# A change to a kernel

A Trainium2 kernel in raw Bass. Each change is traced through the code before it is run; then its result is given, and at the end why.

## The inputs

From the reference program:

~~~python
kernel_name = 'mk_metaformer_d2_conv_nchw768_r4_e2e7c2'
~~~

The reference program's inputs, by name, type and shape:

~~~text
x: float32 [16, 192, 16, 16]
L0_conv_Wg: float32 [16, 192, 192]
L0_conv_bg: float32 [16, 192]
L0_ffn_gate_w: float32 [192, 8]
L0_ffn_w_up: float32 [8, 192, 768]
L0_ffn_b_up: float32 [8, 768]
L0_ffn_w_down: float32 [8, 768, 192]
L0_ffn_b_down: float32 [8, 192]
L1_conv_Wq: float32 [192, 192]
L1_conv_Wk: float32 [192, 192]
L1_conv_Wv: float32 [192, 192]
L1_conv_Wb: float32 [192, 12]
L1_conv_Wo: float32 [192, 192]
L1_ffn_Wg: float32 [192, 8]
L1_ffn_W1: float32 [8, 192, 768]
L1_ffn_b1: float32 [8, 768]
L1_ffn_W2: float32 [8, 768, 192]
L1_ffn_b2: float32 [8, 192]
~~~

## The kernel

This version passes the check below. Parts that the changes do not touch are left out, as marked.

~~~python
from contextlib import ExitStack
import concourse.bass as bass
from concourse import mybir
F32 = mybir.dt.float32
I32 = mybir.dt.int32
U32 = mybir.dt.uint32
ALU = mybir.AluOpType
ACT = mybir.ActivationFunctionType
AX_X = mybir.AxisListType.X
P = 128
def spread(ap, axis, n):
    wide = ap.unsqueeze(axis)
    shape = list(wide.shape)
    shape[axis] = n
    return wide.broadcast_to(shape)
def repeat(eng, trips, body):
    body(0)
# ... lines 18 to 23 stand in the diff
    return not isinstance(i, int)
class Order:
    def __init__(self, eng, sem):
        self.eng, self.sem, self.base, self.k, self.it, self.per = eng, sem, 0, 0, 0, 0
    def mark(self, ins):
        ins.then_inc(self.sem, 1)
        self.k += 1
        return ins
    def wait(self):
        self.eng.wait_ge(self.sem, self.it * self.per + (self.base + self.k))
    def trip(self, i, per):
        self.it, self.per, self.k = i, per, 0
    def end_trip(self):
        assert self.k == self.per, f"the body leaves {self.k} marks"
    def leave(self, trips):
        self.base, self.k, self.it, self.per = self.base + self.per * trips, 0, 0, 0
def metaformer(nc, x, conv_w, conv_b, moe_args, delta_args, out, stages=9):
    B, C, H, W = x.shape
    L = H * W
    T = B * L
    NT = T // P
    CK = C // 2
    NG = conv_w.shape[0]
    GS = 4
    E = moe_args[0][0].shape[1]
    FF = moe_args[0][1].shape[2]
    FK = FF // P
    FH = FF // 2
    SLOT_TILES = 2 * NT + E
# ... lines 53 to 55 left out
    with ExitStack() as top:
        def sb(name, shape, dt=F32, ctx=top):
            return ctx.enter_context(nc.sbuf_tensor(name, shape, dt))
        def ps(name, shape, dt=F32, ctx=top):
            return ctx.enter_context(nc.psum_tensor(name, shape, dt))
        def sem(name):
            return top.enter_context(nc.semaphore(name))
# ... lines 63 to 66 left out
        res = sb("res", [P, NT, C])
        ident = sb("ident", [P, P])
        ones = sb("ones", [P, P])
        before = sb("before", [P, P])
# ... lines 71 to 74 left out
        lane_no = sb("lane_no", [P, 1])
        eps = {e: sb(f"eps{n}", [P, 1]) for n, e in enumerate((1e-5, 1e-6))}
        mu_var = sb("mu_var", [P, NT, 2])
        rstd = sb("rstd", [P, NT])
        bn = sb("bn", [P, GS, 6])
        aggr = sb("aggr", [P, GS, 2])
        fence = sb("fence", [P, 1])
        const_pool = sem("const_pool")
        with ExitStack() as c, nc.Block() as block:
            iota_i = sb("iota_i", [P, P], I32, c)
            @block.gpsimd
            def _(pool):
# ... lines 87 to 95 left out
                order.mark(pool.affine_select(out=ident[:], in_=ident[:], compare_op=ALU.not_equal, fill=1.0,
                                              base=0, pattern=[[-1, P]], channel_multiplier=1))
                order.mark(pool.affine_select(out=before[:], in_=before[:], compare_op=ALU.is_gt, fill=0.0,
                                              base=0, pattern=[[1, P]], channel_multiplier=-1))
                for dst, n, step, mult in ((expert_no, E, 1, 0), (tile_no, LISTED, 1, 0), (lane_no, 1, 0, 1)):
                    order.mark(pool.iota(iota_i[:, 0:n], pattern=[[step, n]], base=0, channel_multiplier=mult))
# ... lines 102 to 137 stand in the diff
            best = sb(nm("best"), [P, NT, 1], ctx=ctx)
            pick = sb(nm("pick"), [P, NT, 2, E], ctx=ctx)
            rank = sb(nm("rank"), [P, NT, 2], ctx=ctx)
            prob = sb(nm("prob"), [P, NT, 2], ctx=ctx)
# ... lines 142 to 149 stand in the diff
                idx = sb(nm("idx"), [P, Q, 8], U32, ctx=rc)
                idf = sb(nm("idf"), [P, Q, 2], ctx=rc)
                taken = sb(nm("taken"), [P, Q, E], ctx=rc)
                carry = sb(nm("carry"), [P, Q + 1, E], ctx=rc)
# ... lines 154 to 160 stand in the diff
                tilesi = sb(nm("tilesi"), [P, E], I32, ctx=rc)
                tiles = sb(nm("tiles"), [P, E], ctx=rc)
                upto = sb(nm("upto"), [P, E], ctx=rc)
                base = sb(nm("base"), [P, E], ctx=rc)
                wide = sb(nm("wide"), [P, NT * 2, E], ctx=rc)
                past = sb(nm("past"), [P, LISTED, E], ctx=rc)
                skipped = sb(nm("skipped"), [P, LISTED, E], ctx=rc)
                lf = sb(nm("lf"), [P, 4, LISTED], ctx=rc)
# ... lines 169 to 182 stand in the diff
                        sp.dma_start(gate[:], gate_w.rearrange("(k c) e -> c k e", k=2)).then_inc(gate_in, 16)
# ... lines 184 to 216 stand in the diff
                        act.activation(ex[:], ex[:], ACT.Exp).then_inc(exp_done, 1)
# ... lines 218 to 225 stand in the diff
                                        pool.indirect_dma_start(
                                            expert_rows, bass.IndirectOffsetOnAxis(row[:, u, q, k:k + 1], 0),
                                            xn[:, u, q, :], None).then_inc(scattered[u], 16)
                        repeat(pool, TRIPS, body)
                        pool.wait_ge(pad_ready, 1)
# ... lines 231 to 258 stand in the diff
                                    order.mark(v.max(top8[:, q, :], lg[:, q, :]))
                                order.wait()
                                order.mark(v.tensor_copy(best[:, group, :], top8[:, :, 0:1]))
                                for q in range(Q):
                                    order.mark(v.max_index(idx[:, q, :], top8[:, q, :], lg[:, q, :]))
                                order.wait()
                                order.mark(v.tensor_copy(idf[:], idx[:, :, 0:2]))
                                order.wait()
                                chosen = pick[:, group, :, :]
                                order.mark(v.tensor_tensor(
# ... lines 269 to 275 stand in the diff
                                order.wait()
                                for q in range(Q):
                                    ins = v.tensor_tensor(carry[:, q + 1, :], carry[:, q, :], taken[:, q, :], ALU.add)
                                    ins.then_inc(carried, 1)
                                    v.wait_ge(carried, g * Q + (q + 1))
                                v.nop().then_inc(carry_ready, 1)
# ... lines 282 to 285 left out
                                order.wait()
                                order.mark(v.tensor_reduce(rank[:, group, :], mine[:], AX_X, ALU.add))
                                order.wait()
                                order.mark(v.scalar_tensor_tensor(rowf[:], idf[:], float(REGION), rank[:, group, :],
                                                                  ALU.mult, ALU.add))
                                order.wait()
# ... lines 292 to 298 stand in the diff
                            order.wait()
                        v.tensor_tensor(ex[:], logits[:], best[:].broadcast_to([P, NT, E]),
                                        ALU.subtract).then_inc(exp_in, 1)
# ... lines 302 to 328 left out
                        v.wait_ge(exp_done, 1)
                        step(v.tensor_reduce(den[:], ex[:], AX_X, ALU.add))
                        step(v.reciprocal(den[:], den[:]))
# ... lines 332 to 337 stand in the diff
                h = sb(nm("h"), [P, 2, FF], ctx=tc)
                hT = sb(nm("hT"), [P, 2, FK, P], ctx=tc)
# ... lines 340 to 349 left out
                TRIPS = SLOT_TILES // 2
                rows_of_tiles = expert_rows.rearrange("(t p) c -> t p c", p=P)
                out_tiles = slot_out.rearrange("(t p) c -> t p c", p=P)
                with nc.Block() as block:
                    @block.sync
                    def _(sp):
                        def load(tile, u):
                            r = sp.value_load(listed[0:1, 1, bass.ds(tile, 1)], min_val=0, max_val=E * REGION // P - 1)
                            sp.dma_start(xt[:, u, :], rows_of_tiles[bass.ds(r, 1), :, :].rearrange("t p c -> (t p) c")).then_inc(x_in[u], 16)
                        for u in range(2):
                            load(u, u)
                        def body(i):
                            for u in range(2):
                                sp.wait_ge(xT_psum, i * 2 + (u + 1))
                                load(i * 2 + (u + 2), u)
# ... lines 365 to 368 left out
                    def _(pe):
# ... lines 370 to 421 left out
                        def body(i):
                            for u in range(2):
                                turn(i * 2 + (u + 1), 1 - u)
                                hidden(i * 2 + (u + 1), 1 - u)
                        repeat(act, TRIPS, body)
                    @block.vector
                    def _(v):
# ... lines 429 to 443 left out
                    def _(pool):
                        def body(i):
                            for u in range(2):
                                pool.wait_ge(y_ready, i * 2 + (u + 1))
                                pool.dma_start(out_tiles[bass.ds(i * 2 + u, 1), :, :].rearrange("t p c -> (t p) c"), y[:, u, :]).then_inc(y_out[u], 16)
                        repeat(pool, TRIPS, body)
                        for u in range(2):
# ... lines 451 to 479 stand in the diff
                                v.scalar_tensor_tensor(one(res, i * 4 + u), got[:, u, 0, :], prob[:, at, 0], one(res, i * 4 + u),
                                                       ALU.mult, ALU.add).then_inc(half_added, 1)
# ... lines 482 to 488 stand in the diff
            D = C // NH
            K = 16
            HB = P // (L // K)
            HALVES = B // HB
            HT = NT // HALVES
# ... lines 494 to 500 stand in the diff
            area1 = sb("area1", [P, 2 * K * P * 2 // 2], ctx=ctx)
            tT = area1[0:CK, :].rearrange("c (k t) -> c k t", k=2)
# ... lines 503 to 509 left out
            wqT = sb("wqT", [CK, 2, P, X], ctx=ctx)
            AREA3 = max(4 * 8 * CK + 8 * C, 4 * HB * X + 8 * C + 4 * C + 16 * CK)
            area3 = sb("area3", [P, AREA3], ctx=ctx)
            k_blk = area3[0:CK, 0:4 * 8 * CK].rearrange("c (u k p m) -> c u k p m", u=2, k=2, p=8)
            kq_out = area3[:, 4 * 8 * CK:4 * 8 * CK + 8 * C].rearrange("p (u g c) -> p u g c", u=2, g=4)
            at = 0
# ... lines 516 to 530 left out
            bank = ps("bank", [P, 8, 512], ctx=ctx)
            kq_rows = dram("kq_rows", [HALVES, P // 4, P, C])
# ... lines 533 to 539 stand in the diff
            S = {s: sem(s) for s in names}
            yk_in = [sem(f"yk_in{u}") for u in range(2)]
            uo_out = [sem(f"uo_out{u}") for u in range(2)]
            kk_out = [sem(f"kk_out{u}_") for u in range(2)]
            heads_of = lambda ap: ap.rearrange("p (h d) -> p h d", d=D)
            heads = lambda ap: ap.rearrange("p t (h d) -> p t h d", d=D)
            with nc.Block() as block:
                @block.gpsimd
                def _(pool):
# ... lines 549 to 554 left out
                    pool.affine_select(out=blocks[:], in_=blocks[:], compare_op=ALU.is_ge, fill=0.0, base=D - 1,
                                       pattern=[[D, HC], [0, D]], channel_multiplier=-1).then_inc(S["d_blocks"], 1)
                    pool.wait_ge(S["d_blocks"], 1)
                    with pool.Fori(0, HALVES) as hb:
                        for c in range(16):
                            u = c % 2
# ... lines 561 to 566 stand in the diff
                @block.sync
                def _(sp):
# ... lines 569 to 575 left out
                    with sp.Fori(0, HALVES) as hb:
# ... lines 577 to 599 left out
                        def load(n, u):
                            for j in range(4):
                                sp.dma_start(yk[32 * j:32 * j + 32, u, :, :],
                                             chunk_in[j, bass.ds(n, 1), :, :, :].rearrange("o x b c -> (o x) b c")).then_inc(yk_in[u], 16)
# ... lines 604 to 626 left out
                def _(pe):
                    pe.wait_ge(S["d_weights"], 16 * 5)
                    with pe.Fori(0, HALVES) as hb:
# ... lines 630 to 649 left out
                        for t in range(K):
                            if t < 2:
                                pe.wait_ge(S["beta_copied"], hb * K + K)
                            else:
                                pe.wait_ge(S["kq_copied"], hb * K + (t - 1))
                            for x in range(2):
                                for k in range(2):
                                    lo = (1 - x) * C + k * CK
                                    last = pe.transpose(bank[0:CK, 6 + t % 2, (2 * x + k) * P:(2 * x + k + 1) * P], qkv[:, t, lo:lo + CK], ident[:])
# ... lines 659 to 666 stand in the diff
                            for g in range(2):
                                for j in range(4):
# ... lines 669 to 721 left out
                def _(act):
                    with act.Fori(0, HALVES) as hb:
# ... lines 724 to 752 left out
                        with act.Fori(0, NCH // 2) as i:
                            for u in range(2):
                                act.wait_ge(S["half_open"], hb + 1)
                                act.wait_ge(S["wq_free"], hb * (NCH + 2) + (i * 2 + (u + 1)))
                                act.activation(wq_n[:, u, :, :, :], wqT[:].rearrange("c k (b n) x -> c k b n x", n=NCH)[:, :, :, bass.ds(i * 2 + u, 1), :].rearrange("c k b o x -> c k b (o x)"),
                                               ACT.Copy).then_inc(S["wq_ready"], 1)
# ... lines 759 to 770 stand in the diff
                        v.wait_ge(S["half_open"], hb + 1)
                        for g in range(4):
# ... lines 773 to 793 left out
                        v.tensor_tensor(heads(qkv[:, :, 0:2 * C]), heads(qkv[:, :, 0:2 * C]), spread(ss[:], 3, D), ALU.mult).then_inc(S["norms"], 1)
                        v.wait_ge(S["gates"], hb + 1)
                        v.wait_ge(S["norms"], hb * 2 + 2)
                        order.mark(v.tensor_tensor(heads(z[:, :, 0, :]), heads(qkv[:, :, 2 * C:3 * C]), spread(beta[:], 3, D), ALU.mult))
                        order.mark(v.tensor_tensor(heads(z[:, :, 1, :]), heads(qkv[:, :, C:2 * C]), spread(beta[:], 3, D), ALU.mult))
                        for c in range(16):
                            u = c % 2
                            v.wait_ge(S["kq_copied"], hb * K + K)
# ... lines 802 to 810 stand in the diff
                            for f in range(2):
                                pr = tmp[:, 0:C * i].rearrange("p (h x j) -> p h x j", h=NH, x=D)
# ... lines 813 to 826 left out
                        def chunks(i):
                            for u in range(2):
# ... lines 829 to 831 left out
                                for s in range(2):
                                    at = slice(64 * s, 64 * s + 64)
# ... lines 834 to 853 left out
                        v.nop().then_inc(S["o_ready"], 1)
                        for j in range(HT):
                            v.wait_ge(S["y_psum_d"], hb * HT + (j + 1))
# ... lines 857 to 864 stand in the diff
                eng.dma_start(w1[0:CK, k, :, :], up[:, k * CK:(k + 1) * CK, :].rearrange("e c f -> c e f")).then_inc(done, 16)
            eng.dma_start(w1[CK:CK + 1, 0, :, :], b_up.rearrange("(o e) f -> o e f", o=1)).then_inc(done, 16)
            for k in range(FK):
                eng.dma_start(w2[:, k, :, :], down[:, k * P:(k + 1) * P, :].rearrange("e p d -> p e d")).then_inc(done, 16)
            eng.dma_start(b2[:].rearrange("p e c -> p (e c)"), b_down.rearrange("e d -> (e d)").partition_broadcast(P)).then_inc(done, 16)
        LOADS = 16 * (2 + 1 + FK + 1)
        with ExitStack() as m0:
            w1 = sb("w1_0", [CK + 1, 2, E, FF], ctx=m0)
            w2 = sb("w2_0", [P, FK, E, C], ctx=m0)
            b2 = sb("b2_0", [P, E, C], ctx=m0)
            w_in = sem("w_in0")
            with ExitStack() as a:
                xc = sb("xc", [CK, 2, T], ctx=a)
                xn = sb("xn", [CK, 2, T], ctx=a)
                BLK = 512
                NB = T // BLK
                GRP = 4
# ... lines 882 to 885 left out
                bias = sb("bias", [CK, 2, NG], ctx=a)
# ... lines 887 to 891 left out
                with ExitStack() as s1:
                    ps_mean = ps("ps_mean", [CK, GRP, BLK], ctx=s1)
                    ps_var = ps("ps_var", [CK, GRP, BLK], ctx=s1)
                    with nc.Block() as block:
                        @block.sync
                        def _(sp):
                            for b in range(0, B, 4):
                                for k in range(2):
                                    sp.dma_start(xc[:, k, b * L:(b + 4) * L].rearrange("c (b l) -> c b l", b=4),
                                                 x[b:b + 4, k * CK:(k + 1) * CK, :, :].rearrange("b c h w -> c b (h w)")).then_inc(x_in, 16)
                            with nc.allow_non_contiguous_dma("a small bias"):
                                for k in range(2):
                                    sp.dma_start(bias[:, k, :], conv_b[:, k * CK:(k + 1) * CK].rearrange("g c -> c g")).then_inc(bias_in, 16)
# ... lines 905 to 950 left out
                with ExitStack() as s2:
# ... lines 952 to 956 left out
                    with nc.Block() as block:
                        @block.sync
                        def _(sp):
                            def body(i):
                                for j in range(GS):
                                    u = j % 2
                                    if later(i) or j >= 2:
                                        sp.wait_ge(wT_psum, i * GS + (j - 1))
                                    sp.dma_start(w_raw[:, u, :, :], conv_w[bass.ds(i * GS + j, 1), :, :].rearrange("o (k p) c -> p (o k) c", k=2)).then_inc(w_raw_in[u], 16)
                            repeat(sp, GS, body)
# ... lines 967 to 992 left out
                        def _(act):
                            def body(i):
                                for j in range(GS):
                                    act.wait_ge(wT_psum, i * GS + (j + 1))
                                    if later(i) or j >= 2:
                                        act.wait_ge(conv_psum, i * GS + (j - 1))
                                    act.activation(w_T[:, j % 2, :, :], ps_w[:, j % 2, 0:2 * C].rearrange("c (k o) -> c k o", k=2), ACT.Copy).then_inc(wT_ready, 1)
                            repeat(act, GS, body)
                        @block.vector
                        def _(v):
                            v.wait_ge(bias_in, 32)
                            def body(i):
                                for j in range(GS):
                                    v.wait_ge(conv_psum, i * GS + (j + 1))
                                    for o in range(2):
                                        v.scalar_tensor_tensor(
                                            places(xc, o, i, j), ps_c[:, j % 2, o * B * 16:(o + 1) * B * 16].rearrange("c (r w) -> c r w", w=W // GS),
                                            bias[:, o, bass.ds(i * GS + j, 1)], places(xc, o, i, j), ALU.add, ALU.add).then_inc(conv_done, 1)
                            repeat(v, GS, body)
                with ExitStack() as s3:
                    ps_t = ps("ps_t", [P, 4, 512], ctx=s3)
                    turned, copied = sem("turned"), sem("copied")
                    with nc.Block() as block:
# ... lines 1016 to 1033 stand in the diff
        if stages >= 4:
            with ExitStack() as m1:
                w1 = sb("w1_1", [CK + 1, 2, E, FF], ctx=m1)
# ... lines 1037 to 1077 stand in the diff
_OUTS = [((16, 192, 16, 16), 'float32')]
def kernel(**inputs):
    import numpy as _np
# ... lines 1081 to 1096 left out
~~~

## The check

Each version is built for the chip and then run in the instruction-level simulator with its race detector on. The run must end, and the outputs must be finite and agree with the reference within bounds. A version can fail by a data race, a semaphore race, a deadlock, NaN or inf, wrong values, a read of memory that it has not written, or a refusal by the build. The simulator fills memory that was never written with NaN and refuses most reads of bytes that still belong to an earlier tile.

## Change 1, to the kernel above

~~~diff
--- before.py
+++ after.py
@@ -18,6 +18,13 @@
     if trips > 1:
         with eng.Fori(1, trips) as i:
             body(i)
+def repeat_to_last(eng, trips, body):
+    body(0, True, trips == 1)
+    if trips > 2:
+        with eng.Fori(1, trips - 1) as i:
+            body(i, False, False)
+    if trips > 1:
+        body(trips - 1, False, True)
 def one(t, i):
     return t[:, bass.ds(i, 1), :].rearrange("p o c -> p (o c)")
 def later(i):
@@ -102,36 +109,38 @@
                     order.wait()
                     order.mark(pool.tensor_copy(dst[:], iota_i[:, 0:n]))
                     order.wait()
-        def token_stats(tag, e):
-            stats_dve, std_ready = sem(f"stats_dve{tag}"), sem(f"std_ready{tag}")
-            with nc.Block() as block:
-                @block.vector
-                def _(v):
-                    order = Order(v, stats_dve)
-                    def body(i):
-                        order.trip(i, 2 * GS + 1)
-                        if later(i):
-                            order.wait()
-                        for u in range(GS):
-                            order.mark(v.bn_stats(bn[:, u, :], one(res, i * GS + u)))
-                        order.wait()
-                        v.tensor_copy(fence[:], lane_no[:])
-                        for u in range(GS):
-                            order.mark(v.bn_aggr(aggr[:, u, :], bn[:, u, :]))
-                        order.wait()
-                        order.mark(v.tensor_copy(mu_var[:, bass.ds(i * GS, GS), :], aggr[:]))
-                        order.end_trip()
-                    repeat(v, NT // GS, body)
-                    order.leave(NT // GS)
-                    v.wait_ge(std_ready, 1)
-                    v.reciprocal(rstd[:], rstd[:])
-                @block.scalar
-                def _(act):
-                    act.wait_ge(stats_dve, (2 * GS + 1) * (NT // GS))
-                    act.activation(rstd[:], mu_var[:, :, 1], ACT.Sqrt, bias=eps[e][:, 0:1]).then_inc(std_ready, 1)
-        def moe(n, act_fn, w1, w2, b2, w_sem, w_full, ctx):
+        STATS_MARKS = 2 * GS + 1
+        dve = sem("dve")
+        stats_ready, std_ready = sem("stats_ready"), sem("std_ready")
+        dve_marked = [0]
+        deviations = [0, 0]
+        def dve_order(v):
+            order = Order(v, dve)
+            order.base = dve_marked[0]
+            return order
+        def dve_leaves(order):
+            dve_marked[0] = order.base + order.k
+        def group_stats(v, order, i):
+            for u in range(GS):
+                order.mark(v.bn_stats(bn[:, u, :], one(res, i * GS + u)))
+            order.wait()
+            v.tensor_copy(fence[:], lane_no[:])
+            for u in range(GS):
+                order.mark(v.bn_aggr(aggr[:, u, :], bn[:, u, :]))
+            order.wait()
+            order.mark(v.tensor_copy(mu_var[:, bass.ds(i * GS, GS), :], aggr[:]))
+        def deviations_act(act, e):
+            deviations[0] += 1
+            act.wait_ge(stats_ready, deviations[0])
+            act.activation(rstd[:], mu_var[:, :, 1], ACT.Sqrt, bias=eps[e][:, 0:1]).then_inc(std_ready, 1)
+        def deviations_dve(v, order):
+            deviations[1] += 1
+            order.wait()
+            v.nop().then_inc(stats_ready, 1)
+            v.wait_ge(std_ready, deviations[1])
+            v.reciprocal(rstd[:], rstd[:])
+        def moe(n, act_fn, w1, w2, b2, w_sem, w_full, ctx, load, next_eps):
             gate_w = moe_args[n][0]
-            token_stats(f"_m{n}", 1e-5)
             nm = lambda s: f"{s}{n}"
             gate = sb(nm("gate"), [CK, 2, E], ctx=ctx)
             logits = sb(nm("logits"), [P, NT, E], ctx=ctx)
@@ -142,8 +151,9 @@
             slot = sb(nm("slot"), [P, NT, 2], U32, ctx=ctx)
             listed = sb(nm("listed"), [P, 2, LISTED], U32, ctx=ctx)
             Q = 4
+            RING = 4
             with ExitStack() as rc:
-                xn = sb(nm("xn"), [P, 2, Q, C], ctx=rc)
+                xn = sb(nm("xn"), [P, RING, Q, C], ctx=rc)
                 xnT = sb(nm("xnT"), [CK, 2, Q, P], ctx=rc)
                 lg = sb(nm("lg"), [P, Q, E], ctx=rc)
                 top8 = sb(nm("top8"), [P, Q, 8], ctx=rc)
@@ -154,7 +164,7 @@
                 place = sb(nm("place"), [P, Q, E], ctx=rc)
                 mine = sb(nm("mine"), [P, Q, 2, E], ctx=rc)
                 rowf = sb(nm("rowf"), [P, Q, 2], ctx=rc)
-                row = sb(nm("row"), [P, 2, Q, 2], U32, ctx=rc)
+                row = sb(nm("row"), [P, RING, Q, 2], U32, ctx=rc)
                 total = sb(nm("total"), [P, E], ctx=rc)
                 padf = sb(nm("padf"), [P, E], ctx=rc)
                 pad = sb(nm("pad"), [P, E], U32, ctx=rc)
@@ -169,14 +179,14 @@
                 ex = sb(nm("ex"), [P, NT, E], ctx=rc)
                 den = sb(nm("den"), [P, NT], ctx=rc)
                 psT = ps(nm("psT"), [CK, 2, Q, P], ctx=rc)
-                psL = ps(nm("psL"), [P, 512], ctx=rc)
+                psL = ps(nm("psL"), [P, 2, 512], ctx=rc)
                 psR = ps(nm("psR"), [P, 512], ctx=rc)
-                (gate_in, dve, xn_ready, xnT_psum, xnT_ready, logits_psum, taken_ready, rank_psum, row_ready,
+                (gate_in, xn_ready, xnT_psum, xnT_ready, logits_psum, taken_ready, rank_psum, row_ready,
                  carry_ready, total_psum, pad_ready, padded, exp_in, exp_done) = [sem(nm(s)) for s in (
-                    "gate_in", "dve", "xn_ready", "xnT_psum", "xnT_ready", "logits_psum", "taken_ready", "rank_psum",
+                    "gate_in", "xn_ready", "xnT_psum", "xnT_ready", "logits_psum", "taken_ready", "rank_psum",
                     "row_ready", "carry_ready", "total_psum", "pad_ready", "padded", "exp_in", "exp_done")]
-                scattered = [sem(nm(f"scattered{u}_")) for u in range(2)]
-                TRIPS = NT // (2 * Q)
+                scattered = [sem(nm(f"scattered{u}_")) for u in range(RING)]
+                TRIPS = NT // (RING * Q)
                 with nc.Block() as block:
                     @block.sync
                     def _(sp):
@@ -184,33 +194,39 @@
                     @block.tensor
                     def _(pe):
                         pe.wait_ge(gate_in, 16)
-                        def body(i):
-                            for u in range(2):
-                                g = i * 2 + u
-                                pe.wait_ge(xn_ready, g * Q + Q)
-                                for q in range(Q):
-                                    for k in range(2):
-                                        last = pe.transpose(psT[:, k, q, :], xn[:, u, q, k * CK:(k + 1) * CK], ident[:])
-                                last.then_inc(xnT_psum, 1)
-                                pe.wait_ge(xnT_ready, g + 1)
-                                for q in range(Q):
-                                    for k in range(2):
-                                        last = pe.matmul(psL[:, q * E:(q + 1) * E], xnT[:, k, q, :], gate[:, k, :],
-                                                         start=k == 0, stop=k == 1)
-                                last.then_inc(logits_psum, 1)
-                                pe.wait_ge(carry_ready, g + 1)
+                        def score(g, u):
+                            pe.wait_ge(xn_ready, g * Q + Q)
+                            for q in range(Q):
+                                for k in range(2):
+                                    last = pe.transpose(psT[:, k, q, :], xn[:, u, q, k * CK:(k + 1) * CK], ident[:])
+                            last.then_inc(xnT_psum, 1)
+                            pe.wait_ge(xnT_ready, g + 1)
+                            for q in range(Q):
+                                for k in range(2):
+                                    last = pe.matmul(psL[:, u % 2, q * E:(q + 1) * E], xnT[:, k, q, :], gate[:, k, :],
+                                                     start=k == 0, stop=k == 1)
+                            last.then_inc(logits_psum, 1)
+                        def body(i, first, last):
+                            for u in range(RING):
+                                g = i * RING + u
+                                if not (last and u == RING - 1):
+                                    score(i * RING + (u + 1), (u + 1) % RING)
+                                pe.wait_ge(carry_ready, i * RING + (u + 1))
                                 pe.matmul(psR[:, 0:Q * E], before[:], taken[:].rearrange("p q e -> p (q e)"),
                                           start=True, stop=False)
                                 pe.matmul(psR[:, 0:Q * E], ones[:], carry[:, 0:Q, :].rearrange("p q e -> p (q e)"),
                                           start=False, stop=True).then_inc(rank_psum, 1)
-                        repeat(pe, TRIPS, body)
-                        pe.wait_ge(row_ready, 2 * TRIPS)
+                        score(0, 0)
+                        repeat_to_last(pe, TRIPS, body)
+                        pe.wait_ge(row_ready, RING * TRIPS)
                         pe.matmul(psR[:, 0:E], ones[:], carry[:, Q, :], start=True, stop=True).then_inc(total_psum, 1)
                     @block.scalar
                     def _(act):
+                        if load:
+                            load(act)
                         def body(i):
-                            for u in range(2):
-                                act.wait_ge(xnT_psum, i * 2 + (u + 1))
+                            for u in range(RING):
+                                act.wait_ge(xnT_psum, i * RING + (u + 1))
                                 act.activation(xnT[:], psT[:], ACT.Copy).then_inc(xnT_ready, 1)
                         repeat(act, TRIPS, body)
                         act.wait_ge(exp_in, 1)
@@ -218,8 +234,8 @@
                     @block.gpsimd
                     def _(pool):
                         def body(i):
-                            for u in range(2):
-                                pool.wait_ge(row_ready, i * 2 + (u + 1))
+                            for u in range(RING):
+                                pool.wait_ge(row_ready, i * RING + (u + 1))
                                 pool.nop(nofuse=True)
                                 for q in range(Q):
                                     for k in range(2):
@@ -231,28 +247,33 @@
                         for e in range(E):
                             pool.indirect_dma_start(expert_rows, bass.IndirectOffsetOnAxis(pad[:, e:e + 1], 0),
                                                     zeros[:], None).then_inc(padded, 16)
-                        for u in range(2):
+                        for u in range(RING):
                             pool.wait_ge(scattered[u], TRIPS * Q * 2 * 16)
                         pool.wait_ge(padded, E * 16)
                     @block.vector
                     def _(v):
-                        order = Order(v, dve)
+                        order = dve_order(v)
                         order.mark(v.memset(carry[:], 0.0))
+                        order.base += 1
                         order.leave(0)
-                        order.base = 1
-                        def body(i):
-                            order.trip(i, 2 * (2 * Q + 11))
-                            for u in range(2):
-                                g = i * 2 + u
-                                if later(i):
-                                    v.wait_ge(scattered[u], i * (Q * 2 * 16))
-                                for q in range(Q):
-                                    at = bass.ds(g * Q + q, 1)
-                                    v.tensor_scalar(xn[:, u, q, :], one(res, g * Q + q), mu_var[:, at, 0], rstd[:, at],
-                                                    ALU.subtract, ALU.mult).then_inc(xn_ready, 1)
+                        def normalise(i, u, first):
+                            at_ring, trip = u % RING, i + u // RING
+                            if u == RING or not first:
+                                v.wait_ge(scattered[at_ring], trip * (Q * 2 * 16))
+                            for q in range(Q):
+                                tile = i * (RING * Q) + (u * Q + q)
+                                at = bass.ds(tile, 1)
+                                v.tensor_scalar(xn[:, at_ring, q, :], one(res, tile), mu_var[:, at, 0], rstd[:, at],
+                                                ALU.subtract, ALU.mult).then_inc(xn_ready, 1)
+                        def body(i, first, last):
+                            order.trip(i, RING * (2 * Q + 11))
+                            for u in range(RING):
+                                g = i * RING + u
+                                if not (last and u == RING - 1):
+                                    normalise(i, u + 1, first)
                                 group = bass.ds(g * Q, Q)
                                 v.wait_ge(logits_psum, g + 1)
-                                order.mark(v.tensor_copy(lg[:], psL[:, 0:Q * E].rearrange("p (q e) -> p q e", q=Q)))
+                                order.mark(v.tensor_copy(lg[:], psL[:, u % 2, 0:Q * E].rearrange("p (q e) -> p q e", q=Q)))
                                 order.wait()
                                 order.mark(v.tensor_copy(logits[:, group, :], lg[:]))
                                 for q in range(Q):
@@ -269,7 +290,7 @@
                                     chosen.rearrange("p q k e -> p (q k) e"), spread(expert_no[:], 1, 2 * Q),
                                     spread(idf[:].rearrange("p q k -> p (q k)"), 2, E), ALU.is_equal))
                                 order.wait()
-                                if later(i) or u:
+                                if not first or u:
                                     v.wait_ge(rank_psum, g)
                                 order.mark(v.tensor_tensor(taken[:], pick[:, group, 0, :], pick[:, group, 1, :], ALU.add))
                                 order.mark(v.tensor_copy(carry[:, 0, :], carry[:, Q, :]))
@@ -292,7 +313,8 @@
                                 v.tensor_copy(row[:, u, :, :], rowf[:]).then_inc(row_ready, 1)
                             order.end_trip()
                         carried = sem(nm("carried"))
-                        repeat(v, TRIPS, body)
+                        normalise(0, 0, True)
+                        repeat_to_last(v, TRIPS, body)
                         order.leave(TRIPS)
                         def step(ins):
                             order.mark(ins)
@@ -332,6 +354,7 @@
                         step(v.tensor_tensor(wide[:].rearrange("p (t k) e -> p t k e", k=2), pick[:], spread(ex[:], 2, 2), ALU.mult))
                         step(v.tensor_reduce(prob[:].rearrange("p t k -> p (t k)"), wide[:], AX_X, ALU.add))
                         step(v.tensor_tensor(prob[:], prob[:], spread(den[:], 2, 2), ALU.mult))
+                        dve_leaves(order)
             with ExitStack() as tc:
                 xt = sb(nm("xt"), [P, 2, C], ctx=tc)
                 xT = sb(nm("xT"), [CK + 1, 2, 2, P], ctx=tc)
@@ -451,29 +474,33 @@
                             pool.wait_ge(y_out[u], 16 * TRIPS)
             with ExitStack() as gc:
                 got = sb(nm("got"), [P, 4, 2, C], ctx=gc)
+                at_idx = sb(nm("at_idx"), [P, 4, 2], U32, ctx=gc)
                 gathered = [sem(nm(f"gathered{u}_")) for u in range(4)]
-                half_added, added = sem(nm("half_added")), sem(nm("added"))
+                half_added, added, idx_set = [sem(nm(s)) for s in ("half_added", "added", "idx_set")]
+                oc = sb(nm("oc"), [CK, 2, 2, L], ctx=gc)
+                ps_o = ps(nm("ps_o"), [CK, 2, 2, L], ctx=gc)
+                if not next_eps:
+                    o_turned, o_copied = sem("o_turned"), sem("o_copied")
+                    o_out = [sem(f"o_out{u}") for u in range(2)]
                 TRIPS = NT // 4
                 with nc.Block() as block:
                     @block.gpsimd
                     def _(pool):
                         def body(i):
                             for u in range(4):
-                                if later(i):
-                                    pool.wait_ge(added, i * 4 + (u - 3))
-                                for k in range(2):
-                                    pool.tensor_copy(at_idx[:, u, k:k + 1], slot[:, bass.ds(i * 4 + u, 1), k]).then_inc(idx_set, 1)
-                                pool.wait_ge(idx_set, i * 8 + (2 * u + 2))
+                                pool.wait_ge(idx_set, i * 4 + (u + 1))
                                 pool.nop(nofuse=True)
                                 for k in range(2):
                                     pool.indirect_dma_start(got[:, u, k, :], None, slot_out,
                                                             bass.IndirectOffsetOnAxis(at_idx[:, u, k:k + 1], 0)).then_inc(gathered[u], 16)
-                        at_idx = sb(nm("at_idx"), [P, 4, 2], U32, ctx=gc)
-                        idx_set = sem(nm("idx_set"))
                         repeat(pool, TRIPS, body)
                     @block.vector
                     def _(v):
-                        def body(i):
+                        order = dve_order(v)
+                        for u in range(4):
+                            v.tensor_copy(at_idx[:, u, :], slot[:, u, :]).then_inc(idx_set, 1)
+                        def body(i, first, last):
+                            order.trip(i, STATS_MARKS if next_eps else 0)
                             for u in range(4):
                                 at = bass.ds(i * 4 + u, 1)
                                 v.wait_ge(gathered[u], i * 32 + 32)
@@ -482,7 +509,57 @@
                                 v.wait_ge(half_added, i * 4 + (u + 1))
                                 v.scalar_tensor_tensor(one(res, i * 4 + u), got[:, u, 1, :], prob[:, at, 1], one(res, i * 4 + u),
                                                        ALU.mult, ALU.add).then_inc(added, 1)
-                        repeat(v, TRIPS, body)
+                                if not last:
+                                    v.wait_ge(added, i * 4 + (u + 1))
+                                    v.tensor_copy(at_idx[:, u, :], one(slot, i * 4 + (u + 4))).then_inc(idx_set, 1)
+                            if next_eps:
+                                if not first:
+                                    order.wait()
+                                if last:
+                                    v.wait_ge(added, i * 4 + 4)
+                                group_stats(v, order, i)
+                        repeat_to_last(v, TRIPS, body)
+                        if next_eps:
+                            order.leave(TRIPS)
+                            deviations_dve(v, order)
+                            dve_leaves(order)
+                    if next_eps:
+                        @block.scalar
+                        def _(act):
+                            deviations_act(act, next_eps)
+                    else:
+                        @block.tensor
+                        def _(pe):
+                            for b in range(B):
+                                pe.wait_ge(added, 2 * b + 2)
+                                if b >= 2:
+                                    pe.wait_ge(o_copied, b - 1)
+                                for k in range(2):
+                                    for s in range(2):
+                                        last = pe.transpose(ps_o[:, b % 2, k, s * P:(s + 1) * P],
+                                                            res[:, 2 * b + s, k * CK:(k + 1) * CK], ident[:])
+                                last.then_inc(o_turned, 1)
+                        @block.scalar
+                        def _(act):
+                            def body(i):
+                                for b in range(2):
+                                    act.wait_ge(o_turned, i * 2 + (b + 1))
+                                    if later(i):
+                                        act.wait_ge(o_out[b], i * 32)
+                                    act.activation(oc[:, b, :, :], ps_o[:, b, :, :], ACT.Copy).then_inc(o_copied, 1)
+                            repeat(act, TRIPS, body)
+                        @block.sync
+                        def _(sp):
+                            def body(i):
+                                for b in range(2):
+                                    sp.wait_ge(o_copied, i * 2 + (b + 1))
+                                    sp.nop(nofuse=True)
+                                    for k in range(2):
+                                        sp.dma_start(out[bass.ds(i * 2 + b, 1), k * CK:(k + 1) * CK, :, :].rearrange("b c h w -> (b c) (h w)"),
+                                                     oc[:, b, k, :]).then_inc(o_out[b], 16)
+                            repeat(sp, TRIPS, body)
+                            for b in range(2):
+                                sp.wait_ge(o_out[b], 32 * TRIPS)
         def delta(ctx):
             wq, wk, wv, wb, wo = delta_args
             NH = wb.shape[1]
@@ -494,7 +571,6 @@
             HC = NH // 2
             X = K + K
             NCH = L // K
-            token_stats("_d", 1e-6)
             w_all = sb("w_all", [CK, 2, 3 * C + NH], ctx=ctx)
             w_o = sb("w_o", [CK, 2, C], ctx=ctx)
             blocks = sb("blocks", [CK, HC, D], ctx=ctx)
@@ -533,7 +609,7 @@
             yk_rows = dram("yk_rows", [HALVES * P, X, 2 * C])
             uo_rows = dram("uo_rows", [HALVES * P, X, C])
             names = ("d_weights", "d_blocks", "d_pool", "half_open", "t_ready", "t_turned", "t_copied", "proj_psum",
-                     "proj_act", "beta_copied", "squares", "norms", "gates", "d_dve", "kq_turned", "kq_copied", "kblk_dve",
+                     "proj_act", "beta_copied", "squares", "norms", "gates", "kq_turned", "kq_copied", "kblk_dve",
                      "kblk_pool", "kk_psum", "kk_copied", "kp_in", "k_out", "z_ready", "w_turned", "w_copied",
                      "y_copied", "y_out", "s_zero", "s_ready", "wq_ready", "ws_psum", "uo_ready", "s_psum", "uo_in",
                      "o_ready", "o_turned_d", "o_copied_d", "y_psum_d", "y_added", "z_rows", "t_added", "wq_free")
@@ -561,6 +637,8 @@
                             pool.wait_ge(S["kq_copied"], hb * K + K)
                             if c >= 2:
                                 pool.wait_ge(S["kk_psum"], hb * 16 + (c - 1))
+                            if c % 3 == 2:
+                                continue
                             pool.tensor_tensor(k_blk[:, u, 0, :, :].rearrange("c p (h t) -> c p h t", h=HC),
                                                spread(wqT[:, 0, 8 * c:8 * c + 8, 0:K], 2, HC), spread(blocks[:], 1, 8),
                                                ALU.mult).then_inc(S["kblk_pool"], 1)
@@ -659,8 +737,8 @@
                             last.then_inc(S["kq_turned"], 1)
                         for c in range(16):
                             u = c % 2
-                            pe.wait_ge(S["kblk_dve"], hb * 16 + (c + 1))
-                            pe.wait_ge(S["kblk_pool"], hb * 16 + (c + 1))
+                            pe.wait_ge(S["kblk_dve"], hb * (16 + 5) + (c + 1 + (c + 1) // 3))
+                            pe.wait_ge(S["kblk_pool"], hb * (16 - 5) + (c + 1 - (c + 1) // 3))
                             v4 = (c // 2) % 2
                             if c >= 4:
                                 pe.wait_ge(S["kk_copied"], hb * 8 + (c // 2 - 1))
@@ -759,12 +837,13 @@
                         for t in range(K):
                             act.wait_ge(S["o_turned_d"], hb * K + (t + 1))
                             act.activation(oT[:, :, t::K], bank[0:CK, 6 + t % 2, 0:2 * P].rearrange("c (k p) -> c k p", k=2), ACT.Copy).then_inc(S["o_copied_d"], 1)
+                    deviations_act(act, 1e-5)
                 @block.vector
                 def _(v):
-                    order = Order(v, S["d_dve"])
+                    order = dve_order(v)
                     v.nop().then_inc(S["half_open"], 1)
                     with v.Fori(0, HALVES) as hb:
-                        order.trip(hb, 16 + 1 + 2 + 1 + 15 * 5 + 2 + 16 * 5)
+                        order.trip(hb, 16 + 1 + 2 + 1 + 15 * 5 + 2 + 16 * 5 + (HT // GS) * STATS_MARKS)
                         def step(ins):
                             order.mark(ins)
                             order.wait()
@@ -802,9 +881,11 @@
                             v.wait_ge(S["d_blocks"], 1)
                             if c >= 2:
                                 v.wait_ge(S["kk_psum"], hb * 16 + (c - 1))
-                            v.tensor_tensor(k_blk[:, u, 1, :, :].rearrange("c p (h t) -> c p h t", h=HC),
-                                            spread(wqT[:, 1, 8 * c:8 * c + 8, 0:K], 2, HC), spread(blocks[:], 1, 8),
-                                            ALU.mult).then_inc(S["kblk_dve"], 1)
+                            mine = (0, 1) if c % 3 == 2 else (1,)
+                            for k in mine:
+                                v.tensor_tensor(k_blk[:, u, k, :, :].rearrange("c p (h t) -> c p h t", h=HC),
+                                                spread(wqT[:, k, 8 * c:8 * c + 8, 0:K], 2, HC), spread(blocks[:], 1, 8),
+                                                ALU.mult).then_inc(S["kblk_dve"], 1)
                         v.wait_ge(S["kp_in"], hb * 16 + 16)
                         step(v.tensor_tensor(kp[:, 0:K, :, :], kp[:, 0:K, :, :], spread(beta[:], 3, K), ALU.mult))
                         for i in range(1, K):
@@ -857,8 +938,16 @@
                             tile = hb * HT + j
                             v.tensor_tensor(one(res, tile), one(res, tile), bank[:, 4 + j % 2, 0:C], ALU.add).then_inc(S["y_added"], 1)
                         v.wait_ge(S["y_added"], hb * HT + HT)
+                        for g in range(HT // GS):
+                            if g:
+                                order.wait()
+                            group_stats(v, order, hb * (HT // GS) + g)
+                        order.wait()
                         v.nop().then_inc(S["half_open"], 1)
                         order.end_trip()
+                    order.leave(HALVES)
+                    deviations_dve(v, order)
+                    dve_leaves(order)
         def load_experts(eng, n, w1, w2, b2, done):
             _, up, b_up, down, b_down = moe_args[n]
             for k in range(2):
@@ -1016,18 +1105,34 @@
                         @block.tensor
                         def _(pe):
                             for t in range(NT):
-                                if t >= 4:
+                                if t >= GS:
                                     pe.wait_ge(copied, t - 3)
                                 for k in range(2):
                                     last = pe.transpose(ps_t[:, t % 4, k * CK:(k + 1) * CK], xc[:, k, t * P:(t + 1) * P], ident[0:CK, 0:CK])
                                 last.then_inc(turned, 1)
                         @block.vector
                         def _(v):
-                            for t in range(NT):
-                                v.wait_ge(turned, t + 1)
-                                v.tensor_copy(res[:, t, :], ps_t[:, t % 4, 0:C]).then_inc(copied, 1)
+                            order = dve_order(v)
+                            def body(i):
+                                order.trip(i, STATS_MARKS)
+                                v.wait_ge(copied, i * GS + GS)
+                                if later(i):
+                                    order.wait()
+                                group_stats(v, order, i)
+                            repeat(v, NT // GS, body)
+                            order.leave(NT // GS)
+                            deviations_dve(v, order)
+                            dve_leaves(order)
+                        @block.scalar
+                        def _(act):
+                            def body(i):
+                                for u in range(GS):
+                                    act.wait_ge(turned, i * GS + (u + 1))
+                                    act.activation(one(res, i * GS + u), ps_t[:, u, 0:C], ACT.Copy).then_inc(copied, 1)
+                            repeat(act, NT // GS, body)
+                            deviations_act(act, 1e-5)
             if stages >= 2:
-                moe(0, ACT.Gelu, w1, w2, b2, w_in, LOADS, m0)
+                moe(0, ACT.Gelu, w1, w2, b2, w_in, LOADS, m0, None, 1e-6)
         if stages >= 3:
             with ExitStack() as d:
                 delta(d)
@@ -1037,41 +1142,7 @@
                 w2 = sb("w2_1", [P, FK, E, C], ctx=m1)
                 b2 = sb("b2_1", [P, E, C], ctx=m1)
                 w_in = sem("w_in1")
-                with nc.Block() as block:
-                    @block.scalar
-                    def _(act):
-                        load_experts(act, 1, w1, w2, b2, w_in)
-                moe(1, ACT.Relu, w1, w2, b2, w_in, LOADS, m1)
-        with ExitStack() as o:
-            oc = sb("oc", [CK, 2, 2, L], ctx=o)
-            ps_o = ps("ps_o", [CK, 2, 2, L], ctx=o)
-            o_turned, o_copied = sem("o_turned"), sem("o_copied")
-            o_out = [sem(f"o_out{u}") for u in range(2)]
-            with nc.Block() as block:
-                @block.tensor
-                def _(pe):
-                    for b in range(B):
-                        if b >= 2:
-                            pe.wait_ge(o_copied, b - 1)
-                        for k in range(2):
-                            for s in range(2):
-                                last = pe.transpose(ps_o[:, b % 2, k, s * P:(s + 1) * P], res[:, 2 * b + s, k * CK:(k + 1) * CK], ident[:])
-                        last.then_inc(o_turned, 1)
-                @block.vector
-                def _(v):
-                    for b in range(B):
-                        v.wait_ge(o_turned, b + 1)
-                        if b >= 2:
-                            v.wait_ge(o_out[b % 2], 32 * (b // 2))
-                        v.tensor_copy(oc[:, b % 2, :, :], ps_o[:, b % 2, :, :]).then_inc(o_copied, 1)
-                @block.sync
-                def _(sp):
-                    for b in range(B):
-                        sp.wait_ge(o_copied, b + 1)
-                        for k in range(2):
-                            sp.dma_start(out[b, k * CK:(k + 1) * CK, :, :].rearrange("c h w -> c (h w)"), oc[:, b % 2, k, :]).then_inc(o_out[b % 2], 16)
-                    for u in range(2):
-                        sp.wait_ge(o_out[u], 32 * (B // 2))
+                moe(1, ACT.Relu, w1, w2, b2, w_in, LOADS, m1, lambda eng: load_experts(eng, 1, w1, w2, b2, w_in), None)
 _INS = ['x', 'L0_conv_Wg', 'L0_conv_bg', 'L0_ffn_gate_w', 'L0_ffn_w_up', 'L0_ffn_b_up', 'L0_ffn_w_down', 'L0_ffn_b_down',
         'L1_conv_Wq', 'L1_conv_Wk', 'L1_conv_Wv', 'L1_conv_Wb', 'L1_conv_Wo', 'L1_ffn_Wg', 'L1_ffn_W1', 'L1_ffn_b1',
         'L1_ffn_W2', 'L1_ffn_b2']
~~~

### Trace

1. Hunks in order.
 - `repeat_to_last` is added: first and last trip unrolled, the middle in `Fori(1, trips-1)`.
 - `token_stats` becomes `group_stats`, `deviations_act`, `deviations_dve`, with one shared semaphore `dve` plus `stats_ready`, `std_ready`. These touch `bn`, `aggr`, `mu_var`, `rstd`.
 - Routing: `xn` and `row` become rings of 4, `psL` becomes two banks, `scattered` has four semaphores, PE `score` and DVE `normalise` run one group ahead, and act may issue `load`.
 - Combine: `at_idx` is written by DVE, statistics follow each 4 tiles, and the output stage moves in (`oc`, `ps_o`, `o_*`).
 - Delta: every third pool half of `k_blk` moves to DVE; statistics run per half.
 - s3: act copies `ps_t` to `res`, DVE makes statistics. The old output block and loader block are removed.

2. Sizes: B=16, C=192, L=256, T=4096, NT=32, CK=96, GS=4. Routing TRIPS is 32//16 = 2, so bodies are (0, first) and (1, last), all Python integers. Combine TRIPS is 8: 0, Fori 1..6, 7.

3. Does the shared `dve` count stay right? `dve_order` sets `base = dve_marked[0]`; a wait is `it*per + base + k`. In s3, `group_stats` makes 4+4+1 = 9 marks, which is STATS_MARKS; 8 trips leave base 72 and `dve_leaves` stores it. In routing the memset mark makes k=1; `order.base += 1` and `leave(0)` clear k, so base is 73. Each trip is 4*(2Q+11), the old per-group count. The final `step` marks stay in k and `dve_leaves` adds k. Only DVE increments `dve`, so no foreign increment can meet a wait.

4. Statistics handshakes. s3 raises `stats_ready` to 1, moe 0 to 2, delta to 3; both `deviations` counters follow. `order.wait()` stands before the nop that increments, so the nop does not signal unfinished work, which answers the Trainium skill's PSUM warning about increments on a trailing nop. The eps values are 1e-5 (s3, for moe 0), 1e-6 (moe 0, for delta), 1e-5 (delta, for moe 1), the same as the removed calls.

5. s3: PE at t≥4 waits `copied` t-3, so t=4 waits 1, tile 0 copied out of bank 0. Act waits `turned` i*4+u+1 and reads bank u. DVE waits `copied` i*4+4 before `bn_stats` of those tiles; for i≥1 `order.wait()` covers reuse of `bn`. Act reads and PE writes fall in different banks.

6. Routing ring. `normalise(0,0,True)` has no wait. In trip 0, groups 1..3 go to fresh slots; u=3 calls `normalise(0,4,True)`: slot 0, trip 1, wait `scattered[0]` ≥ 128. Group 0 issues 8 DMAs of 16, which is 128, after `row_ready` 1, already incremented by DVE at u=0. No cycle. Trip 1, u=0 normalises slot 1 after `scattered[1]` ≥ 128; u=3 skips. The full count is required, and no later DMA on that semaphore can be in flight, because its `row_ready` comes after this wait. `row[:, 0]` is rewritten at group 4, after the slot-0 wait.

7. Does running ahead break `psT`, `xnT` or `psL`? `score(g+1)` overwrites `psT` after the previous score waited `xnT_ready`. Act rewrites `xnT` after `xnT_psum`, attached to a transpose issued behind the matmuls that read `xnT`; the skill's PSUM page says MATMULs start and complete in program order. `psL` bank (g+1)%2 last held group g-1; PE waits `xn_ready` (g+2)*4, raised by a normalise that DVE issues after the `order.wait()` behind the group g-1 copy. `psR` is still gated by `carry_ready`. PSUM holds psT 2, psL 2, psR 1 banks, which is 5 of 8.

8. PE deadlock check: PE scores group 1 before waiting `carry_ready` 1; DVE normalises group 1 before waiting `logits_psum` 1. At the last group both sides skip the extra turn (7 extra plus the first is 8). Act expects 2*4 = 8. `row_ready` reaches 8 = RING*TRIPS.

9. Loader: `load(act)` now starts in the routing block of moe 1; `w1`, `w2`, `b2` are allocated under m1. The waits on `w_sem` are in lines left out. The removed block never waited for its DMAs, so the consumer's wait must already carry that.

10. Combine. The four first `at_idx` copies raise `idx_set` to 4; pool waits i*4+u+1. DVE waits `gathered[u]` i*32+32, adds, waits `added` i*4+u+1, then refills `at_idx[u]` with tile i*4+u+4 and increments. The index words were used (gather complete) and `got[u]` read (`half_added`, `added`) before the next gather can start. Last refill: i=6, u=3, tile 31. The slot count lies far below 2^24.

11. Statistics in combine: at i<7, u=3 has waited `added` i*4+4; at i=7 `if last` waits 32. `not first` waits for the `mu_var` copy. `mu_var` has no other reader in this block.

12. Output inside moe 1: PE waits `added` 2b+2, so tiles 2b and 2b+1 are final. `ps_o` is one bank per parity (2*256 fp32 is 2 KiB). b=2 waits `o_copied` 1. Act reuses `oc[:, b]` after `o_out[b]` ≥ i*32, where two DMAs per trip give 32, a full count. SP ends at 32*8 = 256. The view `(b c) (h w)` merges a size-1 dimension b of stride 49152 with 96 channels of stride 256. Could the builder refuse that merge? The elements reached are exact since b has one index; the builder's treatment of a size-1 dimension is not shown, so a small doubt remains.

13. Delta `k_blk`. Skipped c: 2, 5, 8, 11, 14, five of them. PE wait at c=2: dve 3+1 = 4 (1+1+2), pool 3-1 = 2. At c=15: 21 and 11, matching strides 16+5 and 16-5. Overwrite: DVE at c=2 writes half 0 that pool wrote at c=0; `kk_psum` ≥ 1 shows PE finished c=0. Pool at c=4 waits `kk_psum` 3, past DVE's c=2. Across halves, pool c=0 waits `kq_copied` 32, which follows PE work issued after all of half 0. DVE reads `wqT[:, 0]` under the same `kq_copied` wait pool uses, and `blocks` after `d_blocks`.

14. Delta statistics: HT=16, so four groups, 36 marks, added to `order.trip`. Group index hb*4+g covers tiles of the finished half, after `y_added` hb*16+16. `half_open` is raised later, still by DVE. Act waits `stats_ready` 3 outside its loop, while DVE waits nothing from act in between. `d_dve` is removed from `names`; a use in left-out lines cannot be excluded.

15. Space: `xn` grows 6 KiB, `oc` adds 4 KiB in the combine scope, where the routing and FFN tiles are gone. The total cannot be formed.

16. Weighing: no fault was found. The riskiest new access is the refill of `xn` slot 0 ahead of its turn, closed by `v.wait_ge(scattered[at_ring], trip * (Q * 2 * 16))`. The remaining doubt is the output view's merge and the unseen lines. The forecast is a pass.

Verdict before the run: it passes the check (chance of passing: 82 in 100).

### Result

The version passed the check.

## Why change 1 passed

A near version failed with a semaphore race:

~~~text
SemaphoreRace: PE (I-3777) waits for semaphore $177 kblk_pool >= 2, which can be met by Pool (I-3027) (incremented it to 2) and also by Pool (I-3032) (incremented it to 3): on hardware the wait may pass after either.
~~~

From that version to this one:

~~~diff
--- before.py
+++ after.py
@@ -639,5 +639,4 @@
                                 pool.wait_ge(S["kk_psum"], hb * 16 + (c - 1))
                             if c % 3 == 2:
-                                pool.nop().then_inc(S["kblk_pool"], 1)
                                 continue
                             pool.tensor_tensor(k_blk[:, u, 0, :, :].rearrange("c p (h t) -> c p h t", h=HC),
@@ -740,5 +739,5 @@
                             u = c % 2
                             pe.wait_ge(S["kblk_dve"], hb * (16 + 5) + (c + 1 + (c + 1) // 3))
-                            pe.wait_ge(S["kblk_pool"], hb * 16 + (c + 1))
+                            pe.wait_ge(S["kblk_pool"], hb * (16 - 5) + (c + 1 - (c + 1) // 3))
                             v4 = (c // 2) % 2
                             if c >= 4:
~~~

It could most easily have broken in the `k_blk` handover. Pool now skips c = 2, 5, 8, 11 and 14, so it adds 11 to `kblk_pool` per half while DVE adds 21 to `kblk_dve`. The line that keeps it right is `pe.wait_ge(S["kblk_pool"], hb * (16 - 5) + (c + 1 - (c + 1) // 3))`. With the bare `continue`, each `kblk_pool` increment rides on a Pool `tensor_tensor` that writes `k_blk`. At c = 2 the wait is for 2, already met by c = 1.

The near version kept the count at 16 with `pool.nop().then_inc(S["kblk_pool"], 1)`. Its message says PE's wait for 2 can be met by I-3027, which makes the value 2, and by I-3032, which makes it 3. In the first half c = 0 makes the value 1, so by that count and the order of the numbers I-3027 is the c = 1 `tensor_tensor` and I-3032 the nop of c = 2.

At c = 2 Pool's one new wait, beside the `kq_copied` wait already met, is `kk_psum` ≥ 1, which proves c = 0 finished, not c = 1. The Trainium skill's PSUM page gives the rule: a nop waits only for dispatch of earlier instructions, so its increment is no completion signal. The nop could make the value 2 while c = 1 still writes, and PE would read unfinished `k_blk`. Harm on a chip follows from that page; not run.

The trace in hindsight. The forecast was right. Step 13 decided it: waits of 4 and 2 at c = 2, 21 and 11 at c = 15, and totals per half of 21 and 11 all recount. It checked the counts and buffer reuse but did not say that every `kblk_pool` increment must ride on the producing instruction or be ordered after the earlier increments that PE's wait counts; step 16 named the `xn` ring instead.

Step 11 is false: "`mu_var` has no other reader in this block". `deviations_act(act, next_eps)` reads `mu_var[:, :, 1]` there; `order.wait()` before the `stats_ready` nop orders it.

The pass settles step 12's doubt over the merged output view, step 14's over left-out uses of `d_dve`, and step 15's over space in the build. Step 9 rested on left-out waits.

To carry over. When a change moves some of an engine's work elsewhere and skips those turns, recount each consumer wait per turn and per outer trip. Check that no sequencer nop stands in for a skipped increment while an earlier producer on that engine may still be running.
